# A change to a kernel

A Trainium2 kernel in raw Bass. Each change is traced through the code before it is run; then its result is given, and at the end why.

## The inputs

From the reference program:

~~~python
kernel_name = 'mk_perceiver_d1_seqx_r8_3adc09'
~~~

The reference program's inputs, by name, type and shape:

~~~text
x: float32 [128, 32, 128]
ctx_1024: float32 [128, 257, 128]
mask_Bx1xSxS2_bf0: bool [128, 1, 32, 257]
L0_xattn_wq_w: float32 [128, 128]
L0_xattn_wq_b: float32 [128]
L0_xattn_wk_w: float32 [128, 128]
L0_xattn_wk_b: float32 [128]
L0_xattn_wv_w: float32 [128, 128]
L0_xattn_wv_b: float32 [128]
L0_xattn_wo_w: float32 [128, 128]
L0_xattn_wo_b: float32 [128]
L0_xattn_ln_g: float32 [128]
L0_xattn_ln_b: float32 [128]
L0_attn_Wq: float32 [128, 128]
L0_attn_bq: float32 [128]
L0_attn_Wk: float32 [128, 128]
L0_attn_bk: float32 [128]
L0_attn_Wv: float32 [128, 128]
L0_attn_bv: float32 [128]
L0_attn_Wpos: float32 [128, 128]
L0_attn_Wout: float32 [128, 128]
L0_attn_bout: float32 [128]
L0_attn_u_bias: float32 [16, 8]
L0_attn_v_bias: float32 [16, 8]
L0_attn_ln_gamma: float32 [128]
L0_attn_ln_beta: float32 [128]
L0_ffn_router_w: float32 [128, 8]
L0_ffn_router_b: float32 [8]
L0_ffn_routed_w1: float32 [8, 128, 64]
L0_ffn_routed_w3: float32 [8, 128, 64]
L0_ffn_routed_w2: float32 [8, 64, 128]
L0_ffn_shared_w1: float32 [2, 128, 64]
L0_ffn_shared_w3: float32 [2, 128, 64]
L0_ffn_shared_w2: float32 [2, 64, 128]
~~~

## The kernel

This version passes the check below. Parts that the changes do not touch are left out, as marked.

~~~python
import math
import numpy as np
import concourse.bass as bass
from concourse import mybir
NB, S, D = 128, 32, 128
S2 = 257
ARENA = 13900
HEADS, HD = 16, 8
P = 128
BT = P // S
TILES = NB // BT
GT = 4
PR = 4
SOFT = 2
SOFT0 = 4
AHEADS = 3
HG = P // S
POS = 2 * S - 1
EXPERTS, HID, SHARED = 8, 64, 2
FR, FS = EXPERTS * HID, SHARED * HID
FF = FR + FS
CHUNKS = FF // P
EPS = 1e-5
DK = float(np.float32(np.sqrt(np.float16(HD))) + np.float32(1e-8))
GW = D + 1
OW = 36
WEIGHT_BLOCKS = [
    ("xwq", D), ("xwk", D), ("xwv", D), ("xwo", D),
    ("awq", D), ("awk", D), ("awv", D), ("awp", D), ("awo", D),
    ("xbq", 1), ("xbk", 1), ("xbv", 1), ("abq", 1), ("abk", 1), ("u", 1), ("v", 1), ("gamma", 1), ("beta", 1),
    ("pe", POS), ("ident", P), ("blk32", 32), ("blk128", P), ("head16", HEADS), ("vmask", 32), ("ones4", 4),
    ("batch_row", P), ("batch_tile", TILES), ("lower", EXPERTS * EXPERTS),
    ("w1", FF), ("w3", FF), ("w2", FF), ("router", EXPERTS),
]
ROW_BLOCKS = [("xbv", D), ("xbo", D), ("ln_g", D), ("ln_b", D), ("abv", D), ("abo", D), ("rb", EXPERTS)]
def offsets(blocks):
    at, out = 0, {}
    for name, n in blocks:
        out[name] = (at, n)
        at += n
    return out, at
WEIGHT_AT, WEIGHT_COLS = offsets(WEIGHT_BLOCKS)
ROW_AT, ROW_COLS = offsets(ROW_BLOCKS)
EARLY_COLS = WEIGHT_AT["w1"][0]
EARLY_X = 4
def perceiver_kernel(nc, x, ctx_main, ctx_last, mask, weights, rows, out, pos_scratch, v_scratch):
    f32 = mybir.dt.float32
    ALU = mybir.AluOpType
    ACT = mybir.ActivationFunctionType
    AX = mybir.AxisListType.X
    from contextlib import ExitStack
    ctx = ExitStack()
    with ctx:
        def sb(name, shape, dt=f32):
            return ctx.enter_context(nc.sbuf_tensor(name, shape, dt))
        def sem(name):
            return ctx.enter_context(nc.semaphore(name))
        w_sb = sb("w_sb", [P, WEIGHT_COLS])
        row_sb = sb("row_sb", [P, ROW_COLS])
        def W(name):
            at, n = WEIGHT_AT[name]
            return w_sb[:, at:at + n]
        def ROW(name):
            at, n = ROW_AT[name]
            return row_sb[:, at:at + n]
# ... lines 66 to 82 left out
        def phase():
            at = [0]
            def part(name, shape):
                n = int(np.prod(shape[1:]))
                assert at[0] + n <= ARENA, name
                flat = arena[0:shape[0], at[0]:at[0] + n]
                at[0] += n
                names = [f"d{k}" for k in range(len(shape) - 1)]
                if len(names) == 1:
                    return flat
                return flat.rearrange(f"p ({' '.join(names)}) -> p {' '.join(names)}", **dict(zip(names[1:], shape[2:])))
            return part
# ... lines 95 to 143 left out
        x3t = feed_part("x3t", [P, 2, P])
        lg = feed_part("lg", [P, 2, EXPERTS])
        m8 = feed_part("m8", [P, 2, 8])
        dz = feed_part("dz", [P, 2])
        th = feed_part("th", [P, 2])
# ... lines 149 to 154 left out
        sg = feed_part("sg", [P, 2, FF])
        sgg = feed_part("sgg", [P, 2, FR])
        hh = feed_part("hh", [P, 2, FF])
        ht = feed_part("ht", [P, 2, FF])
        bank = [ctx.enter_context(nc.psum_tensor(f"bank{n}", [P, 512], f32)) for n in range(8)]
# ... lines 160 to 176 left out
        xnt_ps, xnt_done, qk_ps, q_done, k_done, v_ps, v_done = (
            sem(n) for n in ("xnt_ps", "xnt_done", "qk_ps", "q_done", "k_done", "v_ps", "v_done"))
        v_stored = [sem("v_stored0"), sem("v_stored1")]
        qv_done, p_ps, p_done = sem("qv_done"), sem("p_ps"), sem("p_done")
        pos_stored = [sem(f"pos_stored{r}") for r in range(PR)]
        pos_first = [sem(f"pos_first{t}") for t in range(GT)]
        pos_in = [sem("pos_in0"), sem("pos_in1")]
        vrep_in = [sem("vrep_in0"), sem("vrep_in1")]
        kblk_in = [sem("kblk_in0"), sem("kblk_in1")]
        kblk_soft = [sem("kblk_soft0"), sem("kblk_soft1")]
        vblk_done, xb_done, qu_done, s_ps, sc_done, mx_done, z_done, e_done = (
            sem(n) for n in ("vblk_done", "xb_done", "qu_done", "s_ps", "sc_done", "mx_done", "z_done", "e_done"))
        et_ps, et_done, o_ps, rden_done, cn_done, cnt_ps, cnt_done, a_ps, x_att = (
            sem(n) for n in ("et_ps", "et_done", "o_ps", "rden_done", "cn_done", "cnt_ps", "cnt_done", "a_ps", "x_att"))
        st3_done, mv3_done, ve3_done, rs3_done, x3_done = (sem(n) for n in ("st3_done", "mv3_done", "ve3_done", "rs3_done", "x3_done"))
        x3t_ps, x3t_done, ab_ps, ffb_ps, sg_done = (sem(n) for n in ("x3t_ps", "x3t_done", "ab_ps", "ffb_ps", "sg_done"))
        lg_ps, lg_done, m8_done, dz_done, th_done, side_done, share_done, gt_done, eq_done, eql_done, cmp_done, rank_done, gates_done = (
            sem(n) for n in ("lg_ps", "lg_done", "m8_done", "dz_done", "th_done", "side_done", "share_done", "gt_done", "eq_done",
                             "eql_done", "cmp_done", "rank_done", "gates_done"))
        sgg_done, h_done, ht_ps, ht_done, f_ps, x_out = (
            sem(n) for n in ("sgg_done", "h_done", "ht_ps", "ht_done", "f_ps", "x_out"))
        out_stored = [sem("out_stored0"), sem("out_stored1")]
        x_tok = x.rearrange("(t b) s d -> (b s) t d", b=BT)
        out_tok = out.rearrange("(t b) s d -> t (b s) d", b=BT)
        def at(buf, t):
            return buf[:, bass.ds(t, 1), :].rearrange("p o n -> p (o n)")
        def dram_at(ap, t):
            return ap[bass.ds(t, 1)].rearrange("o p n -> (o p) n")
        def pipeline(eng, step, depth, unroll=2, last=0):
            peel = -(-depth // unroll) * unroll
            for i in range(peel):
                step(i, i % unroll, lambda k, i=i: i >= k)
            with eng.Fori(0, (TILES - last - peel) // unroll) as turn:
                for n in range(unroll):
                    step(unroll * turn + (peel + n), n, lambda k: True)
            for i in range(TILES - last, TILES + depth):
                step(i, i % unroll, lambda k, i=i: i - k < TILES)
        def rounds(eng, body, total, ring=2):
            for slot in range(ring):
                body(slot, slot, True)
            with eng.Fori(0, total // ring - 1) as turn:
                for slot in range(ring):
                    body(ring * turn + (ring + slot), slot, False)
        def loads_in(t, slot, n, ring=2):
            return t * (16 // ring * n) + (16 * n - 16 // ring * n * slot)
        def group_in(t, m, n):
            return (t - m) * (2 * n) + 16 * n
        def cap(count):
            return min(count, TILES) if isinstance(count, int) else count
        def is_step(i, n):
            return isinstance(i, int) and i == n
        def load_keys(eng, t, slot, h, signal):
            eng.dma_start(k_blk[HD * h:HD * h + HD, slot, h, :],
                          k_all[HD * h:HD * h + HD, bass.ds(t * P, GT * P)]).then_inc(signal[slot], 16)
# ... lines 231 to 254 left out
            def store_position(i, slot):
                sp.wait_ge(p_done, i + 1 + PR)
                sp.dma_start(pos_scratch[:, bass.ds(i, 1), :].rearrange("b o n -> b (o n)"), pos_st[:, slot, :]).then_inc(pos_stored[slot], 16)
            def load_values(g, slot):
                sp.dma_start(v_rep[:, slot, :, :].rearrange("p b d -> p (b d)"),
                             v_tok[:, :, bass.ds(g * (GT * BT * D), GT * BT * D)].broadcast_to([HG, S, GT * BT * D])).then_inc(vrep_in[slot], 16)
# ... lines 261 to 335 left out
            def spread(t, n, on):
                slot, group, r = n % 2, n // GT, n % GT
                if r == 0:
                    pool.wait_ge(vrep_in[group], group_in(t, n, 1))
                if on(2):
                    pool.wait_ge(o_ps, t - 1)
                pool.tensor_tensor(v_blk[:, slot, :, :, 0:32], v_rep[:, group, BT * r:BT * r + BT, :].rearrange("p b (g n) -> p b g n", g=HG),
                                   W("vmask").unsqueeze(1).unsqueeze(1).broadcast_to([P, BT, HG, 32]), ALU.mult).then_inc(vblk_done, 1)
                pool.tensor_tensor(at(x_all, t), at(x_all, t), ROW("abo"), ALU.add).then_inc(xb_done, 1)
            def load_ahead(t, n):
                slot = (n // GT + 1) % 2
                if n % GT >= SOFT:
                    return
                if n % GT == 0:
                    pool.wait_ge(s_ps, t)
                load_keys(pool, t + (GT - n % GT), slot, HEADS - SOFT + n % GT, kblk_soft)
# ... lines 352 to 365 left out
            def gate(i, slot, on):
                if on(0):
                    pool.wait_ge(ve3_done, i + 1)
                    pool.tensor_tensor(rs3[:, slot:slot + 1], ve3[:, slot:slot + 1], half[:], ALU.pow).then_inc(rs3_done, 1)
                if on(2):
                    pool.wait_ge(sg_done, i - 1)
                    pool.wait_ge(gates_done, i - 1)
                    pool.tensor_tensor(sgg[:, slot, :].rearrange("p (e n) -> p e n", e=EXPERTS), sg[:, slot, 0:FR].rearrange("p (e n) -> p e n", e=EXPERTS),
                                       gates[:, slot, :].unsqueeze(2).broadcast_to([P, EXPERTS, HID]), ALU.mult).then_inc(sgg_done, 1)
            pipeline(pool, gate, 2)
        @block.scalar
        def _(act):
# ... lines 378 to 381 left out
            def cross(i, slot, on):
                if on(0):
                    act.wait_ge(xt_ps, i + 1)
                    act.activation(x1t[:, slot, :], bank[0][:, 0:P], ACT.Copy).then_inc(xt_done, 1)
                    if on(2):
                        act.wait_ge(vs_ps, i - 1)
                    act.wait_ge(g_ps, 2 * i + 1)
                    act.activation(g_sb[:, slot, 0:2, :], bank[2][:, 0:2 * GW].rearrange("p (b n) -> p b n", b=2), ACT.Copy).then_inc(g_done, 1)
                    if on(2):
                        act.wait_ge(c_ps, i - 1)
                    act.wait_ge(qt_ps, i + 1)
                    act.activation(qt[:, slot, :], bank[0][:, P:2 * P], ACT.Identity, bias=xbq_s, scale=1.0 / DK).then_inc(qt_done, 1)
                if on(5):
                    s = (slot + 1) % 2
# ... lines 396 to 398 left out
                    act.wait_ge(xnt_ps, i - 4)
                    act.activation(xnt[:, s, :], bank[7][:, 0:P], ACT.Identity, bias=W("beta"), scale=W("gamma")).then_inc(xnt_done, 1)
                if on(0):
                    act.wait_ge(g_ps, 2 * i + 2)
                    act.activation(g_sb[:, slot, 2:4, :], bank[3][:, 0:2 * GW].rearrange("p (b n) -> p b n", b=2), ACT.Copy).then_inc(g_done, 1)
                if on(5):
                    act.wait_ge(qk_ps, i - 4)
                    act.activation(q_all[:, bass.ds((i - 5) * BT, BT), :].rearrange("p b s -> p (b s)"), bank[7][:, P:2 * P], ACT.Copy).then_inc(q_done, 1)
                    act.activation(k_all[:, bass.ds((i - 5) * P, P)], bank[7][:, 2 * P:3 * P], ACT.Identity, bias=W("abk")).then_inc(k_done, 1)
            pipeline(act, cross, 7)
# ... lines 409 to 411 left out
            def query_position(i, slot):
                act.wait_ge(p_ps, i + 1)
                act.activation(qv[:, slot, :], q_all[:, :, bass.ds(i, 1)].rearrange("p b o -> p (b o)"), ACT.Identity, bias=qv_b).then_inc(qv_done, 1)
# ... lines 415 to 421 left out
            def attend(i, n, on):
                slot, other = n % 2, (n + 1) % 2
                if on(3):
                    act.wait_ge(et_ps, i - 2)
                    if on(5):
                        act.wait_ge(o_ps, i - 4)
                    act.activation(et[:, other, :, :].rearrange("p g n -> p (g n)"), bank[2 + other][:, :], ACT.Copy).then_inc(et_done, 1)
                if on(2):
                    act.wait_ge(z_done, i - 1)
                    if on(4):
                        act.wait_ge(et_ps, i - 3)
                    act.activation(e_sb[:, slot, :], z_sb[:, slot, :], ACT.Exp, scale=1.0 / math.sqrt(HD)).then_inc(e_done, 1)
                if on(4):
                    act.wait_ge(cnt_ps, i - 3)
                    if on(6):
                        act.wait_ge(a_ps, i - 5)
                    act.activation(cnt[:, slot, :], bank[5][:, 0:P], ACT.Copy).then_inc(cnt_done, 1)
                if on(0):
                    if on(2):
                        act.wait_ge(s_ps, i - 1)
                    act.activation(qu[:, slot, :], q_all[:, bass.ds(i * BT, BT), :].rearrange("p b s -> p (b s)"), ACT.Identity, bias=qu_b).then_inc(qu_done, 1)
                r = n % GT
                if 0 < r <= AHEADS and not (isinstance(i, int) and (i < GT or i >= TILES - GT)):
                    if r == 1:
                        act.wait_ge(s_ps, i - 1)
                    load_keys(act, i + (GT - r), (n // GT + 1) % 2, HEADS - SOFT - r, kblk_in)
            pipeline(act, attend, 6, 2 * GT, 2 * GT)
            def feed(i, slot, on):
                if on(0):
                    act.wait_ge(x3t_ps, i + 1)
                    if on(2):
                        act.wait_ge(ffb_ps, i - 1)
                    act.activation(x3t[:, slot, :], bank[6][:, 0:P], ACT.Copy).then_inc(x3t_done, 1)
                if on(2):
                    act.wait_ge(ht_ps, i - 1)
                    if on(4):
                        act.wait_ge(f_ps, i - 3)
                    act.activation(ht[:, slot, 512:FF], bank[2 + 2 * slot][:, 2 * FS:3 * FS], ACT.Copy)
                    act.activation(ht[:, slot, 0:512], bank[3][:, :], ACT.Copy).then_inc(ht_done, 1)
                if on(0):
                    act.wait_ge(dz_done, i + 1)
                    act.activation(th[:, slot:slot + 1], dz[:, slot:slot + 1], ACT.Tanh, scale=0.5).then_inc(th_done, 1)
                    if on(2):
                        act.wait_ge(h_done, i - 1)
                        act.wait_ge(sgg_done, i - 1)
                    act.wait_ge(ab_ps, i + 1)
                    act.activation(sg[:, slot, 0:FR], bank[0][:, :], ACT.Silu)
                    act.wait_ge(ffb_ps, i + 1)
                    act.activation(sg[:, slot, FR:FF], bank[2 + 2 * slot][:, 0:FS], ACT.Silu).then_inc(sg_done, 1)
            pipeline(act, feed, 4)
        @block.vector
        def _(dve):
            dve.wait_ge(weights_in, 32)
            dve.tensor_scalar(xbq_s, W("xbq"), 1.0 / DK, None, ALU.mult).then_inc(cols_set, 1)
            dve.tensor_scalar(xbv_n, W("xbv"), float(S2), None, ALU.mult).then_inc(cols_set, 1)
            dve.tensor_tensor(qu_b, W("abq"), W("u"), ALU.add).then_inc(cols_set, 1)
            dve.tensor_tensor(qv_b, W("abq"), W("v"), ALU.add).then_inc(cols_set, 1)
            dve.tensor_scalar(bk_heads[:], W("blk128"), W("xbk"), None, ALU.mult).then_inc(bk_set, 1)
            dve.wait_ge(pos_keys, 1)
            dve.tensor_tensor(pos_blk[:], bank[1][:, 0:POS].unsqueeze(1).broadcast_to([P, HEADS, POS]),
                              W("head16").unsqueeze(2).broadcast_to([P, HEADS, POS]), ALU.mult).then_inc(pos_blk_set, 1)
            dve.wait_ge(x_in, 16)
            dve.wait_ge(cols_set, 4)
            def moments(slot, src, stat, mv, ve, st_sem, mv_sem, ve_sem, count, scale, eps):
                dve.bn_stats(stat[:, slot, :], src).then_inc(st_sem, 1)
                dve.wait_ge(st_sem, count)
                dve.nop(nofuse=True)
                dve.bn_aggr(mv[:, slot, :], stat[:, slot, :]).then_inc(mv_sem, 1)
                dve.wait_ge(mv_sem, count)
                dve.tensor_scalar(ve[:, slot:slot + 1], mv[:, slot, 1:2], scale, eps, ALU.mult, ALU.add).then_inc(ve_sem, 1)
            def mask_flags():
                dve.wait_ge(mask_in, 16)
                dve.tensor_reduce(flag[:, 0:1], mask_sb[:].bitcast(mybir.dt.int32), AX, ALU.max).then_inc(flag_set, 1)
                dve.wait_ge(flag_set, 1)
                dve.tensor_scalar(flag[:, 1:2], flag[:, 0:1], 0.0, None, ALU.is_gt).then_inc(flag_set, 1)
                dve.wait_ge(flag_set, 2)
                dve.tensor_scalar(flag_tile[:], W("batch_tile"), flag[:, 1:2], None, ALU.mult).then_inc(ftile_set, 1)
            def mask_poison():
                dve.wait_ge(poison_sum, 1)
                dve.tensor_scalar(poison[:], bank[6][:, 0:TILES], -3.0e38, 3.0e38, ALU.mult, ALU.mult).then_inc(poison_set, 1)
                dve.wait_ge(poison_set, 1)
            def cross(i, slot, on):
                other = (slot + 1) % 2
                if on(1):
# ... lines 506 to 508 left out
                    dve.wait_ge(rs1_done, i)
                    dve.tensor_scalar(x1[:, other, :], at(x_all, i - 1), mv1[:, other, 0:1], rs1[:, other:other + 1], ALU.subtract, ALU.mult).then_inc(x1_done, 1)
                if on(6):
                    dve.wait_ge(x_new, i - 5)
# ... lines 513 to 519 left out
                if on(4):
                    dve.wait_ge(y_ps, i - 3)
                    dve.wait_ge(x1b_done, i - 3)
                    dve.scalar_tensor_tensor(y_sb[:, slot, :], bank[6][:, 0:D], poison[:, bass.ds(i - 4, 1)], at(x1b, i - 4),
                                             ALU.add, ALU.add).then_inc(y_done, 1)
                    dve.wait_ge(y_done, i - 3)
                    moments(slot, y_sb[:, slot, :], stn, mvn, ven, stn_done, mvn_done, ven_done, i - 3, 1.0, EPS)
                if on(3):
                    dve.wait_ge(m_ps, i - 2)
                    dve.tensor_tensor(m_sb[:, other, :, :], bank[5][:, 0:BT * 32].rearrange("p (b n) -> p b n", b=BT),
                                      W("blk32").unsqueeze(1).broadcast_to([P, BT, 32]), ALU.mult).then_inc(m_done, 1)
                if on(6):
                    if on(8):
                        dve.wait_ge(xnt_ps, i - 7)
                    dve.wait_ge(rs2_done, i - 5)
                    dve.tensor_scalar(xn[:, slot, :], at(x_all, i - 6), mv2[:, slot, 0:1], rs2[:, slot:slot + 1], ALU.subtract, ALU.mult).then_inc(xn_done, 1)
                if on(7):
                    dve.wait_ge(v_ps, i - 6)
                    if on(9):
                        dve.wait_ge(v_stored[other], loads_in(i - 9, other, 1))
                    dve.tensor_tensor(v_st[:, other, :], bank[6][:, P:2 * P], ROW("abv"), ALU.add).then_inc(v_done, 1)
                if on(2):
                    dve.wait_ge(t_ps, i - 1)
                    for b in range(BT):
                        dve.scalar_tensor_tensor(t_sb[:, slot, b, :], ROW("xbv"), g_sb[:, slot, b, D:GW],
                                                 bank[4][:, b * D:(b + 1) * D], ALU.mult, ALU.add).then_inc(t_done, 1)
                if on(3):
                    dve.wait_ge(c_ps, i - 2)
                    dve.wait_ge(rv_done, i - 2)
                    dve.tensor_tensor(ct_sb[:, other, :], bank[5][:, P:2 * P], rv_sb[:, other, :], ALU.add).then_inc(ct_done, 1)
                if on(2):
                    dve.wait_ge(vs_ps, i - 1)
                    dve.tensor_scalar(vs_sb[:, slot, :], bank[1][:, P:P + BT], xbv_n, None, ALU.add).then_inc(vs_done, 1)
                if on(4):
                    if on(6):
                        dve.wait_ge(fin_mul, i - 5)
                    dve.wait_ge(rsn_done, i - 3)
                    dve.tensor_scalar(yn[:, slot, :], y_sb[:, slot, :], mvn[:, slot, 0:1], rsn[:, slot:slot + 1], ALU.subtract, ALU.mult).then_inc(yn_done, 1)
                if on(2):
                    dve.wait_ge(vs_done, i - 1)
                    dve.wait_ge(r_ps, i - 1)
                    dve.tensor_tensor(rv_sb[:, slot, :].rearrange("p (b s) -> p b s", b=BT), bank[1][:, 0:P].rearrange("p (b s) -> p b s", b=BT),
                                      vs_sb[:, slot, :].unsqueeze(2).broadcast_to([P, BT, S]), ALU.mult).then_inc(rv_done, 1)
                if is_step(i, 2):
                    mask_flags()
            pipeline(dve, cross, 9)
            dve.sem_inc(p_done, PR)
            def keep_positions(i, slot, first):
                dve.wait_ge(p_ps, i + 1 + PR)
                if not first:
                    dve.wait_ge(pos_stored[slot], loads_in(i - PR, slot, 1, PR))
                dve.tensor_copy(pos_st[:, slot, :], bank[slot][:, :]).then_inc(p_done, 1)
            rounds(dve, keep_positions, S, PR)
            def heads(ap):
                return ap.rearrange("p (h j) -> p h j", h=HEADS)
            def attend(i, n, on):
                slot, other = n % 2, (n + 1) % 2
                if on(4):
                    dve.wait_ge(a_ps, i - 3)
                    dve.wait_ge(xb_done, i - 3)
                    dve.tensor_tensor(at(x_all, i - 4), bank[6][:, 0:D], at(x_all, i - 4), ALU.add).then_inc(x_att, 1)
                if on(0):
                    dve.wait_ge(s_ps, i + 1)
                    if isinstance(i, int) and i < GT:
                        dve.wait_ge(pos_first[i], 16)
                    elif n % GT == 0:
                        dve.wait_ge(pos_in[n // GT], group_in(i, n, 1) - (16 if n < GT else 0))
                    dve.tensor_tensor(sc[:, slot, :], bank[slot][:, :], pos_sb[:, n // GT, n % GT, :], ALU.add).then_inc(sc_done, 1)
                if on(0):
                    dve.wait_ge(sc_done, i + 1)
# ... lines 590 to 599 left out
                if on(2):
# ... lines 601 to 603 left out
                    dve.tensor_tensor(cn[:, slot, :].rearrange("p (g h n) -> p g h n", g=HG, h=HG),
                                      bank[4][:, 0:HG * OW].rearrange("p (g n) -> p g n", g=HG)[:, :, 0:32].rearrange("p g (h n) -> p g h n", h=HG),
                                      rden[:, slot, :, :].unsqueeze(3).broadcast_to([P, HG, HG, HD]), ALU.mult).then_inc(cn_done, 1)
            pipeline(dve, attend, 4, 2 * GT)
            def feed(i, slot, on):
                other = (slot + 1) % 2
                L = lg[:, slot, :]
                mine = L.unsqueeze(2).broadcast_to([P, EXPERTS, EXPERTS])
                theirs = L.unsqueeze(1).broadcast_to([P, EXPERTS, EXPERTS])
                if on(5):
                    dve.wait_ge(f_ps, i - 4)
                    dve.tensor_tensor(at(x_all, i - 5), bank[5][:, 0:D], at(x_all, i - 5), ALU.add).then_inc(x_out, 1)
                if on(1):
                    if on(3):
                        dve.wait_ge(x3t_ps, i - 2)
                    dve.wait_ge(rs3_done, i)
                    dve.tensor_scalar(x3[:, other, :], at(x_all, i - 1), mv3[:, other, 0:1], rs3[:, other:other + 1], ALU.subtract, ALU.mult).then_inc(x3_done, 1)
                if on(2):
                    dve.wait_ge(lg_ps, i - 1)
                    dve.tensor_tensor(L, bank[6][:, P:P + EXPERTS], ROW("rb"), ALU.add).then_inc(lg_done, 1)
                if on(3):
                    if on(5):
                        dve.wait_ge(ht_ps, i - 4)
                    dve.wait_ge(sg_done, i - 2)
                    dve.tensor_tensor(hh[:, other, FR:FF], bank[2 + 2 * other][:, FS:2 * FS], sg[:, other, FR:FF], ALU.mult)
                if on(2):
                    dve.wait_ge(lg_done, i - 1)
                    dve.nop(nofuse=True)
                    dve.max(m8[:, slot, :], L).then_inc(m8_done, 1)
                    dve.tensor_tensor(cmp_eq[:, slot], theirs, mine, ALU.is_equal).then_inc(eq_done, 1)
                    dve.wait_ge(m8_done, i - 1)
                    dve.tensor_tensor(dz[:, slot:slot + 1], m8[:, slot, 0:1], m8[:, slot, 1:2], ALU.subtract).then_inc(dz_done, 1)
                    dve.tensor_tensor(cmp_gt[:, slot], theirs, mine, ALU.is_gt).then_inc(gt_done, 1)
                    dve.wait_ge(eq_done, i - 1)
                    dve.tensor_tensor(cmp_eq[:, slot], cmp_eq[:, slot], W("lower").rearrange("p (a b) -> p a b", a=EXPERTS), ALU.mult).then_inc(eql_done, 1)
                if on(3):
                    dve.wait_ge(sgg_done, i - 2)
                    dve.tensor_tensor(hh[:, other, 0:FR], bank[1 + 6 * other][:, :], sgg[:, other, :], ALU.mult).then_inc(h_done, 1)
                if on(2):
                    dve.wait_ge(eql_done, i - 1)
                    dve.wait_ge(gt_done, i - 1)
                    dve.tensor_tensor(cmp_gt[:, slot], cmp_gt[:, slot], cmp_eq[:, slot], ALU.add).then_inc(cmp_done, 1)
                if on(0):
                    if is_step(i, 0):
                        dve.wait_ge(x_att, TILES)
                    dve.bn_stats(st3[:, slot, :], at(x_all, i)).then_inc(st3_done, 1)
                if on(2):
                    dve.wait_ge(cmp_done, i - 1)
                    dve.tensor_reduce(rank[:, slot, :], cmp_gt[:, slot], AX, ALU.add).then_inc(rank_done, 1)
                if on(0):
                    dve.wait_ge(st3_done, i + 1)
                    dve.nop(nofuse=True)
                    dve.bn_aggr(mv3[:, slot, :], st3[:, slot, :]).then_inc(mv3_done, 1)
                if on(2):
                    dve.wait_ge(rank_done, i - 1)
                    dve.tensor_scalar(side[:, slot, :], rank[:, slot, :], -1.0, 0.5, ALU.mult, ALU.add).then_inc(side_done, 1)
                if on(0):
                    if on(2):
                        dve.wait_ge(rs3_done, i - 1)
                    dve.wait_ge(mv3_done, i + 1)
                    dve.tensor_scalar(ve3[:, slot:slot + 1], mv3[:, slot, 1:2], 1.0, EPS, ALU.mult, ALU.add).then_inc(ve3_done, 1)
                if on(2):
                    dve.wait_ge(side_done, i - 1)
                    dve.wait_ge(th_done, i - 1)
                    dve.tensor_scalar(share[:, slot, :], side[:, slot, :], th[:, slot:slot + 1], 0.5, ALU.mult, ALU.add).then_inc(share_done, 1)
                    dve.wait_ge(share_done, i - 1)
                    if on(4):
                        dve.wait_ge(sgg_done, i - 3)
                    dve.scalar_tensor_tensor(gates[:, slot, :], rank[:, slot, :], 2.0, share[:, slot, :], ALU.is_lt, ALU.mult).then_inc(gates_done, 1)
            pipeline(dve, feed, 5)
        @block.tensor
        def _(pe):
            pe.wait_ge(weights_in, 32)
            mm = nc.tensor.matmul
            ident = W("ident")
            mm(bank[1][:, 0:POS], W("awp"), W("pe"), start=True, stop=True).then_inc(pos_keys, 1)
            pe.wait_ge(pos_blk_set, 1)
            pe.wait_ge(bk_set, 1)
            def cross(j, slot, on):
                other = (slot + 1) % 2
                def gram(half):
                    g = bank[2 + half]
                    for n in range(2):
                        b = 2 * half + n
                        o = g[:, n * GW:(n + 1) * GW]
                        mm(o, c_sb[:, slot, b, 0, 0:D], c_sb[:, slot, b, 0, :], start=True, stop=False)
                        mm(o, c_sb[:, slot, b, 1, 0:D], c_sb[:, slot, b, 1, :], start=False, stop=False)
                        last = mm(o, cl_sb[:, slot, b, 0:D], cl_sb[:, slot, b, :], start=False, stop=True)
                    last.then_inc(g_ps, 1)
                if on(0):
                    pe.wait_ge(x1_done, j + 1)
                    nc.tensor.transpose(bank[0][:, 0:P], x1[:, slot, :], ident).then_inc(xt_ps, 1)
                    pe.wait_ge(ctx_in[slot], loads_in(j, slot, 2))
                    gram(0)
                    pe.wait_ge(xt_done, j + 1)
                    mm(bank[0][:, P:2 * P], W("xwq"), x1t[:, slot, :], start=True, stop=True).then_inc(qt_ps, 1)
                if on(5):
                    if on(6):
                        pe.wait_ge(k_done, j - 5)
                    pe.wait_ge(xn_done, j - 4)
                    nc.tensor.transpose(bank[7][:, 0:P], xn[:, other, :], ident).then_inc(xnt_ps, 1)
                if on(2):
                    if on(6):
                        pe.wait_ge(v_done, j - 5)
                    if is_step(j, 2):
                        pe.wait_ge(ftile_set, 1)
                        mm(bank[6][:, 0:TILES], W("batch_row"), flag_tile[:], start=True, stop=True).then_inc(poison_sum, 1)
                        pe.wait_ge(poison_set, 1)
                    pe.wait_ge(ct_done, j - 1)
# ... lines 713 to 737 left out
                if on(0):
                    for b in range(BT):
                        if b % 2 == 0:
                            pe.wait_ge(g_done, 2 * j + 1 + b // 2)
                        last = mm(bank[4][:, b * D:(b + 1) * D], g_sb[:, slot, b, 0:D], W("xwv"), start=True, stop=True)
                    last.then_inc(t_ps, 1)
                    mm(bank[1][:, P:P + BT], W("xwv"), g_sb[:, slot, :, D], start=True, stop=True).then_inc(vs_ps, 1)
                if on(1):
                    pe.wait_ge(m_done, j)
                    pe.nop(nofuse=True)
                    for b in range(BT):
                        for g in range(HG):
                            r = slice(32 * g, 32 * g + 32)
                            last = mm(bank[5][r, P + S * b:P + S * b + S], m_sb[r, other, b, :], qt[r, other, S * b:S * b + S], start=True, stop=True)
                    last.then_inc(c_ps, 1)
            pipeline(pe, cross, 5)
            pe.sem_inc(p_ps, PR)
# ... lines 755 to 765 left out
            def attend(j, n, on):
                slot, other = n % 2, (n + 1) % 2
                if on(0):
# ... lines 769 to 776 left out
                    for b in range(BT):
                        last = mm(bank[slot][S * b:S * b + S, :].rearrange("p (h j) -> p h j", h=HEADS), qu[:, slot, S * b:S * b + S],
                                  k_blk[:, n // GT, :, P * (n % GT) + S * b:P * (n % GT) + S * b + S], start=True, stop=True)
                    last.then_inc(s_ps, 1)
                if on(3):
                    pe.wait_ge(cn_done, j - 2)
                    if on(4):
                        pe.wait_ge(cnt_done, j - 3)
                    nc.tensor.transpose(bank[5][:, 0:P], cn[:, other, :], ident).then_inc(cnt_ps, 1)
                if on(2):
                    pe.wait_ge(et_done, j - 1)
# ... lines 788 to 790 left out
                    for g in range(HG):
                        for b in range(BT):
                            last = mm(bank[4][S * b:S * b + S, g * OW:(g + 1) * OW], et[:, slot, g, S * b:S * b + S],
                                      v_blk[:, slot, b, g, :], start=True, stop=True)
                    last.then_inc(o_ps, 1)
                if on(3):
                    pe.wait_ge(cnt_done, j - 2)
                    if on(4):
                        pe.wait_ge(x_att, j - 3)
                    mm(bank[6][:, 0:D], cnt[:, other, :], W("awo"), start=True, stop=True).then_inc(a_ps, 1)
                if on(1):
                    pe.wait_ge(e_done, j)
                    if on(3):
                        pe.wait_ge(et_done, j - 2)
                    for g in range(HG):
                        last = nc.tensor.transpose(bank[2 + other][:, g * P:(g + 1) * P], e_sb[:, other, g * P:(g + 1) * P], ident)
                    last.then_inc(et_ps, 1)
            pipeline(pe, attend, 3, 2 * GT)
            pe.wait_ge(x_att, TILES)
            pe.wait_ge(late_weights_in, 16)
            def feed(j, slot, on):
                if on(0):
                    pe.wait_ge(x3_done, j + 1)
                    if on(1):
                        pe.wait_ge(lg_done, j)
                    nc.tensor.transpose(bank[6][:, 0:P], x3[:, slot, :], ident).then_inc(x3t_ps, 1)
                if on(2):
                    pe.wait_ge(h_done, j - 1)
                    if on(3):
                        pe.wait_ge(ht_done, j - 2)
                    for c in range(CHUNKS):
                        o = bank[3][:, c * P:(c + 1) * P] if c < 4 else bank[2 + 2 * slot][:, 2 * FS:3 * FS]
                        last = nc.tensor.transpose(o, hh[:, slot, c * P:(c + 1) * P], ident)
                    last.then_inc(ht_ps, 1)
                if on(0):
                    pe.wait_ge(x3t_done, j + 1)
                    mm(bank[6][:, P:P + EXPERTS], x3t[:, slot, :], W("router"), start=True, stop=True).then_inc(lg_ps, 1)
                    if on(1):
                        pe.wait_ge(sg_done, j)
                    mm(bank[0][:, :], x3t[:, slot, :], W("w1")[:, 0:FR], start=True, stop=True).then_inc(ab_ps, 1)
                    mm(bank[1 + 6 * slot][:, :], x3t[:, slot, :], W("w3")[:, 0:FR], start=True, stop=True)
                    if on(2):
                        pe.wait_ge(ht_done, j - 1)
                    mm(bank[2 + 2 * slot][:, 0:FS], x3t[:, slot, :], W("w1")[:, FR:FF], start=True, stop=True)
                    mm(bank[2 + 2 * slot][:, FS:2 * FS], x3t[:, slot, :], W("w3")[:, FR:FF], start=True, stop=True).then_inc(ffb_ps, 1)
                if on(2):
                    pe.wait_ge(ht_done, j - 1)
                    if on(3):
                        pe.wait_ge(x_out, j - 2)
                    for c in range(CHUNKS):
                        last = mm(bank[5][:, 0:D], ht[:, slot, c * P:(c + 1) * P], W("w2")[:, c * D:(c + 1) * D],
                                  start=(c == 0), stop=(c == CHUNKS - 1))
                    last.then_inc(f_ps, 1)
            pipeline(pe, feed, 2)
def position_table():
    pos = np.arange(S, dtype=np.float32)[:, None]
    div = np.exp(np.arange(0, D, 2, dtype=np.float32) * np.float32(-math.log(10000.0) / D)).astype(np.float32)
    ang = pos * div
    plus = np.stack([np.sin(ang), np.cos(ang)], axis=-1).reshape(S, D)
    minus = np.stack([np.sin(-ang), np.cos(-ang)], axis=-1).reshape(S, D)
    return np.concatenate([plus[::-1], minus[1:]], axis=0).astype(np.float32)
def shape_tables():
    p = np.arange(P)
    f = lambda a: np.ascontiguousarray(a, dtype=np.float32)
    e = np.arange(EXPERTS)
    return {
        "pe": f(position_table().T),
        "ident": f(np.eye(P)),
        "blk32": f((p[:, None] % 32) // HD == np.arange(32)[None] // HD),
        "blk128": f(p[:, None] // HD == p[None] // HD),
        "head16": f(p[:, None] // HD == np.arange(HEADS)[None]),
        "vmask": f(p[:, None] // S == np.arange(32)[None] // HD),
        "ones4": f(p[:, None] // S == np.arange(4)[None]),
        "batch_row": f(p[:, None] % BT == p[None] // S),
        "batch_tile": f(p[:, None] // BT == np.arange(TILES)[None]),
        "lower": f(np.broadcast_to((e[None, :] < e[:, None]).reshape(1, -1), (P, EXPERTS * EXPERTS))),
    }
def kernel(**inputs):
    import concourse.bacc as bacc
    from concourse.bass_utils import run_bass_kernel_spmd
    a = {k: np.asarray(v) for k, v in inputs.items()}
    X, A, F = "L0_xattn_", "L0_attn_", "L0_ffn_"
    def experts(name):
        return np.concatenate([a[F + "routed_" + name].transpose(1, 0, 2).reshape(D, FR),
                               a[F + "shared_" + name].transpose(1, 0, 2).reshape(D, FS)], axis=1)
    w2 = np.concatenate([a[F + "routed_w2"].reshape(FR, D), a[F + "shared_w2"].reshape(FS, D)], axis=0)
    col = lambda name: a[name].reshape(P, 1)
    parts = {
        "xwq": a[X + "wq_w"].T, "xwk": a[X + "wk_w"].T, "xwv": a[X + "wv_w"].T, "xwo": a[X + "wo_w"].T,
        "awq": a[A + "Wq"].T, "awk": a[A + "Wk"].T, "awv": a[A + "Wv"].T, "awp": a[A + "Wpos"].T, "awo": a[A + "Wout"].T,
        "w1": experts("w1"), "w3": experts("w3"),
        "w2": w2.reshape(CHUNKS, P, D).transpose(1, 0, 2).reshape(P, FF), "router": a[F + "router_w"],
        "xbq": col(X + "wq_b"), "xbk": col(X + "wk_b"), "xbv": col(X + "wv_b"), "abq": col(A + "bq"), "abk": col(A + "bk"),
        "u": col(A + "u_bias"), "v": col(A + "v_bias"), "gamma": col(A + "ln_gamma"), "beta": col(A + "ln_beta"),
        **shape_tables(),
    }
    weights = np.ascontiguousarray(np.concatenate([parts[n] for n, _ in WEIGHT_BLOCKS], axis=1))
    vectors = {"xbv": a[X + "wv_b"], "xbo": a[X + "wo_b"], "ln_g": a[X + "ln_g"], "ln_b": a[X + "ln_b"],
               "abv": a[A + "bv"], "abo": a[A + "bout"], "rb": a[F + "router_b"]}
    rows = np.ascontiguousarray(np.concatenate([vectors[n] for n, _ in ROW_BLOCKS]))
    c = a["ctx_1024"]
    ctx_main = np.ascontiguousarray(c[:, :2 * P].reshape(TILES, BT, 2, P, D).transpose(0, 3, 1, 2, 4))
    ctx_last = np.ascontiguousarray(c[:, 2 * P].reshape(TILES, BT, D))
    mask = np.ascontiguousarray(a["mask_Bx1xSxS2_bf0"]).reshape(NB, S * S2)
    arrays = {"in_x": np.ascontiguousarray(a["x"]), "in_ctx_main": ctx_main, "in_ctx_last": ctx_last,
              "in_mask": mask, "in_weights": weights, "in_rows": rows}
    nc = bacc.Bacc("TRN2", target_bir_lowering=False, num_devices=1)
    f32 = mybir.dt.float32
    args = [nc.dram_tensor(n, v.shape, mybir.dt.from_np(v.dtype), kind="ExternalInput").ap() for n, v in arrays.items()]
    out = nc.dram_tensor("out_x", (NB, S, D), f32, kind="ExternalOutput").ap()
    pos_scratch = nc.dram_tensor("pos_scratch", (NB, S, HEADS * S), f32, kind="Internal").ap()
    v_scratch = nc.dram_tensor("v_scratch", (S, TILES, BT, D), f32, kind="Internal").ap()
# ... lines 903 to 906 left out
~~~

## The check

Each version is built for the chip and then run in the instruction-level simulator with its race detector on. The run must end, and the outputs must be finite and agree with the reference within bounds. A version can fail by a data race, a semaphore race, a deadlock, NaN or inf, wrong values, a read of memory that it has not written, or a refusal by the build. The simulator fills memory that was never written with NaN and refuses most reads of bytes that still belong to an earlier tile.

## Change 1, to the kernel above

~~~diff
--- before.py
+++ after.py
@@ -20,6 +20,7 @@
 FR, FS = EXPERTS * HID, SHARED * HID
 FF = FR + FS
 CHUNKS = FF // P
+SW = EXPERTS + 2 * FS
 EPS = 1e-5
 DK = float(np.float32(np.sqrt(np.float16(HD))) + np.float32(1e-8))
 GW = D + 1
@@ -30,7 +31,7 @@
     ("xbq", 1), ("xbk", 1), ("xbv", 1), ("abq", 1), ("abk", 1), ("u", 1), ("v", 1), ("gamma", 1), ("beta", 1),
     ("pe", POS), ("ident", P), ("blk32", 32), ("blk128", P), ("head16", HEADS), ("vmask", 32), ("ones4", 4),
     ("batch_row", P), ("batch_tile", TILES), ("lower", EXPERTS * EXPERTS),
-    ("w1", FF), ("w3", FF), ("w2", FF), ("router", EXPERTS),
+    ("w1", FR), ("w3", FR), ("shared", SW), ("w2", FF),
 ]
 ROW_BLOCKS = [("xbv", D), ("xbo", D), ("ln_g", D), ("ln_b", D), ("abv", D), ("abo", D), ("rb", EXPERTS)]
 def offsets(blocks):
@@ -189,9 +190,10 @@
         et_ps, et_done, o_ps, rden_done, cn_done, cnt_ps, cnt_done, a_ps, x_att = (
             sem(n) for n in ("et_ps", "et_done", "o_ps", "rden_done", "cn_done", "cnt_ps", "cnt_done", "a_ps", "x_att"))
         st3_done, mv3_done, ve3_done, rs3_done, x3_done = (sem(n) for n in ("st3_done", "mv3_done", "ve3_done", "rs3_done", "x3_done"))
-        x3t_ps, x3t_done, ab_ps, ffb_ps, sg_done = (sem(n) for n in ("x3t_ps", "x3t_done", "ab_ps", "ffb_ps", "sg_done"))
-        lg_ps, lg_done, m8_done, dz_done, th_done, side_done, share_done, gt_done, eq_done, eql_done, cmp_done, rank_done, gates_done = (
-            sem(n) for n in ("lg_ps", "lg_done", "m8_done", "dz_done", "th_done", "side_done", "share_done", "gt_done", "eq_done",
+        x3t_ps, x3t_done, shared_ps, w1_ps, w3_ps, sg_done = (
+            sem(n) for n in ("x3t_ps", "x3t_done", "shared_ps", "w1_ps", "w3_ps", "sg_done"))
+        lg_done, m8_done, dz_done, th_done, side_done, share_done, gt_done, eq_done, eql_done, cmp_done, rank_done, gates_done = (
+            sem(n) for n in ("lg_done", "m8_done", "dz_done", "th_done", "side_done", "share_done", "gt_done", "eq_done",
                              "eql_done", "cmp_done", "rank_done", "gates_done"))
         sgg_done, h_done, ht_ps, ht_done, f_ps, x_out = (
             sem(n) for n in ("sgg_done", "h_done", "ht_ps", "ht_done", "f_ps", "x_out"))
@@ -447,28 +449,29 @@
                     load_keys(act, i + (GT - r), (n // GT + 1) % 2, HEADS - SOFT - r, kblk_in)
             pipeline(act, attend, 6, 2 * GT, 2 * GT)
             def feed(i, slot, on):
+                other = (slot + 1) % 2
+                if on(3):
+                    act.wait_ge(ht_ps, i - 2)
+                    if on(5):
+                        act.wait_ge(f_ps, i - 4)
+                    act.activation(ht[:, other, 0:512], bank[3][:, :], ACT.Copy)
+                    act.activation(ht[:, other, 512:FF], bank[6][:, P:2 * P], ACT.Copy).then_inc(ht_done, 1)
+                if on(1):
+                    if on(3):
+                        act.wait_ge(h_done, i - 2)
+                        act.wait_ge(sgg_done, i - 2)
+                    act.wait_ge(shared_ps, i)
+                    act.activation(sg[:, other, FR:FF], bank[2 + 2 * other][:, EXPERTS:EXPERTS + FS], ACT.Silu)
+                    act.wait_ge(dz_done, i)
+                    act.activation(th[:, other:other + 1], dz[:, other:other + 1], ACT.Tanh, scale=0.5).then_inc(th_done, 1)
+                    act.wait_ge(w1_ps, i)
+                    act.activation(sg[:, other, 0:FR], bank[0][:, :], ACT.Silu).then_inc(sg_done, 1)
                 if on(0):
                     act.wait_ge(x3t_ps, i + 1)
                     if on(2):
-                        act.wait_ge(ffb_ps, i - 1)
+                        act.wait_ge(w3_ps, i - 1)
                     act.activation(x3t[:, slot, :], bank[6][:, 0:P], ACT.Copy).then_inc(x3t_done, 1)
-                if on(2):
-                    act.wait_ge(ht_ps, i - 1)
-                    if on(4):
-                        act.wait_ge(f_ps, i - 3)
-                    act.activation(ht[:, slot, 512:FF], bank[2 + 2 * slot][:, 2 * FS:3 * FS], ACT.Copy)
-                    act.activation(ht[:, slot, 0:512], bank[3][:, :], ACT.Copy).then_inc(ht_done, 1)
-                if on(0):
-                    act.wait_ge(dz_done, i + 1)
-                    act.activation(th[:, slot:slot + 1], dz[:, slot:slot + 1], ACT.Tanh, scale=0.5).then_inc(th_done, 1)
-                    if on(2):
-                        act.wait_ge(h_done, i - 1)
-                        act.wait_ge(sgg_done, i - 1)
-                    act.wait_ge(ab_ps, i + 1)
-                    act.activation(sg[:, slot, 0:FR], bank[0][:, :], ACT.Silu)
-                    act.wait_ge(ffb_ps, i + 1)
-                    act.activation(sg[:, slot, FR:FF], bank[2 + 2 * slot][:, 0:FS], ACT.Silu).then_inc(sg_done, 1)
-            pipeline(act, feed, 4)
+            pipeline(act, feed, 5)
         @block.vector
         def _(dve):
             dve.wait_ge(weights_in, 32)
@@ -619,13 +622,13 @@
                     dve.wait_ge(rs3_done, i)
                     dve.tensor_scalar(x3[:, other, :], at(x_all, i - 1), mv3[:, other, 0:1], rs3[:, other:other + 1], ALU.subtract, ALU.mult).then_inc(x3_done, 1)
                 if on(2):
-                    dve.wait_ge(lg_ps, i - 1)
-                    dve.tensor_tensor(L, bank[6][:, P:P + EXPERTS], ROW("rb"), ALU.add).then_inc(lg_done, 1)
+                    dve.wait_ge(shared_ps, i - 1)
+                    dve.tensor_tensor(L, bank[2 + 2 * slot][:, 0:EXPERTS], ROW("rb"), ALU.add).then_inc(lg_done, 1)
                 if on(3):
                     if on(5):
                         dve.wait_ge(ht_ps, i - 4)
                     dve.wait_ge(sg_done, i - 2)
-                    dve.tensor_tensor(hh[:, other, FR:FF], bank[2 + 2 * other][:, FS:2 * FS], sg[:, other, FR:FF], ALU.mult)
+                    dve.tensor_tensor(hh[:, other, FR:FF], bank[2 + 2 * other][:, EXPERTS + FS:SW], sg[:, other, FR:FF], ALU.mult)
                 if on(2):
                     dve.wait_ge(lg_done, i - 1)
                     dve.nop(nofuse=True)
@@ -637,6 +640,7 @@
                     dve.wait_ge(eq_done, i - 1)
                     dve.tensor_tensor(cmp_eq[:, slot], cmp_eq[:, slot], W("lower").rearrange("p (a b) -> p a b", a=EXPERTS), ALU.mult).then_inc(eql_done, 1)
                 if on(3):
+                    dve.wait_ge(w3_ps, i - 2)
                     dve.wait_ge(sgg_done, i - 2)
                     dve.tensor_tensor(hh[:, other, 0:FR], bank[1 + 6 * other][:, :], sgg[:, other, :], ALU.mult).then_inc(h_done, 1)
                 if on(2):
@@ -809,39 +813,38 @@
             pe.wait_ge(x_att, TILES)
             pe.wait_ge(late_weights_in, 16)
             def feed(j, slot, on):
+                other = (slot + 1) % 2
+                if on(3):
+                    pe.wait_ge(h_done, j - 2)
+                    if on(4):
+                        pe.wait_ge(ht_done, j - 3)
+                    for c in range(4):
+                        nc.tensor.transpose(bank[3][:, c * P:(c + 1) * P], hh[:, other, c * P:(c + 1) * P], ident)
+                if on(1):
+                    pe.wait_ge(x3t_done, cap(j))
+                if on(3):
+                    nc.tensor.transpose(bank[6][:, P:2 * P], hh[:, other, 4 * P:FF], ident).then_inc(ht_ps, 1)
+                if on(1):
+                    if on(3):
+                        pe.wait_ge(h_done, j - 2)
+                    mm(bank[2 + 2 * other][:, 0:SW], x3t[:, other, :], W("shared"), start=True, stop=True).then_inc(shared_ps, 1)
+                    if on(2):
+                        pe.wait_ge(sg_done, j - 1)
+                    mm(bank[0][:, :], x3t[:, other, :], W("w1"), start=True, stop=True).then_inc(w1_ps, 1)
+                    mm(bank[1 + 6 * other][:, :], x3t[:, other, :], W("w3"), start=True, stop=True).then_inc(w3_ps, 1)
+                if on(3):
+                    pe.wait_ge(ht_done, j - 2)
                 if on(0):
                     pe.wait_ge(x3_done, j + 1)
-                    if on(1):
-                        pe.wait_ge(lg_done, j)
                     nc.tensor.transpose(bank[6][:, 0:P], x3[:, slot, :], ident).then_inc(x3t_ps, 1)
-                if on(2):
-                    pe.wait_ge(h_done, j - 1)
-                    if on(3):
-                        pe.wait_ge(ht_done, j - 2)
+                if on(3):
+                    if on(4):
+                        pe.wait_ge(x_out, j - 3)
                     for c in range(CHUNKS):
-                        o = bank[3][:, c * P:(c + 1) * P] if c < 4 else bank[2 + 2 * slot][:, 2 * FS:3 * FS]
-                        last = nc.tensor.transpose(o, hh[:, slot, c * P:(c + 1) * P], ident)
-                    last.then_inc(ht_ps, 1)
-                if on(0):
-                    pe.wait_ge(x3t_done, j + 1)
-                    mm(bank[6][:, P:P + EXPERTS], x3t[:, slot, :], W("router"), start=True, stop=True).then_inc(lg_ps, 1)
-                    if on(1):
-                        pe.wait_ge(sg_done, j)
-                    mm(bank[0][:, :], x3t[:, slot, :], W("w1")[:, 0:FR], start=True, stop=True).then_inc(ab_ps, 1)
-                    mm(bank[1 + 6 * slot][:, :], x3t[:, slot, :], W("w3")[:, 0:FR], start=True, stop=True)
-                    if on(2):
-                        pe.wait_ge(ht_done, j - 1)
-                    mm(bank[2 + 2 * slot][:, 0:FS], x3t[:, slot, :], W("w1")[:, FR:FF], start=True, stop=True)
-                    mm(bank[2 + 2 * slot][:, FS:2 * FS], x3t[:, slot, :], W("w3")[:, FR:FF], start=True, stop=True).then_inc(ffb_ps, 1)
-                if on(2):
-                    pe.wait_ge(ht_done, j - 1)
-                    if on(3):
-                        pe.wait_ge(x_out, j - 2)
-                    for c in range(CHUNKS):
-                        last = mm(bank[5][:, 0:D], ht[:, slot, c * P:(c + 1) * P], W("w2")[:, c * D:(c + 1) * D],
+                        last = mm(bank[5][:, 0:D], ht[:, other, c * P:(c + 1) * P], W("w2")[:, c * D:(c + 1) * D],
                                   start=(c == 0), stop=(c == CHUNKS - 1))
                     last.then_inc(f_ps, 1)
-            pipeline(pe, feed, 2)
+            pipeline(pe, feed, 3)
 def position_table():
     pos = np.arange(S, dtype=np.float32)[:, None]
     div = np.exp(np.arange(0, D, 2, dtype=np.float32) * np.float32(-math.log(10000.0) / D)).astype(np.float32)
@@ -870,16 +873,17 @@
     from concourse.bass_utils import run_bass_kernel_spmd
     a = {k: np.asarray(v) for k, v in inputs.items()}
     X, A, F = "L0_xattn_", "L0_attn_", "L0_ffn_"
-    def experts(name):
-        return np.concatenate([a[F + "routed_" + name].transpose(1, 0, 2).reshape(D, FR),
-                               a[F + "shared_" + name].transpose(1, 0, 2).reshape(D, FS)], axis=1)
+    def routed(name):
+        return a[F + "routed_" + name].transpose(1, 0, 2).reshape(D, FR)
+    def shared(name):
+        return a[F + "shared_" + name].transpose(1, 0, 2).reshape(D, FS)
     w2 = np.concatenate([a[F + "routed_w2"].reshape(FR, D), a[F + "shared_w2"].reshape(FS, D)], axis=0)
     col = lambda name: a[name].reshape(P, 1)
     parts = {
         "xwq": a[X + "wq_w"].T, "xwk": a[X + "wk_w"].T, "xwv": a[X + "wv_w"].T, "xwo": a[X + "wo_w"].T,
         "awq": a[A + "Wq"].T, "awk": a[A + "Wk"].T, "awv": a[A + "Wv"].T, "awp": a[A + "Wpos"].T, "awo": a[A + "Wout"].T,
-        "w1": experts("w1"), "w3": experts("w3"),
-        "w2": w2.reshape(CHUNKS, P, D).transpose(1, 0, 2).reshape(P, FF), "router": a[F + "router_w"],
+        "w1": routed("w1"), "w3": routed("w3"), "shared": np.concatenate([a[F + "router_w"], shared("w1"), shared("w3")], axis=1),
+        "w2": w2.reshape(CHUNKS, P, D).transpose(1, 0, 2).reshape(P, FF),
         "xbq": col(X + "wq_b"), "xbk": col(X + "wk_b"), "xbv": col(X + "wv_b"), "abq": col(A + "bq"), "abk": col(A + "bk"),
         "u": col(A + "u_bias"), "v": col(A + "v_bias"), "gamma": col(A + "ln_gamma"), "beta": col(A + "ln_beta"),
         **shape_tables(),
~~~

### Trace

1. The diff, hunk by hunk.
- `SW = EXPERTS + 2 * FS` = 264.
- Weight blocks: w1 and w3 shrink to 512 columns, "shared" (264) is new, "router" goes.
- Semaphores: `lg_ps`, `ab_ps`, `ffb_ps` go; `shared_ps`, `w1_ps`, `w3_ps` come.
- ACT feed: tile offsets become 3 (ht), 1 (sg, th), 0 (x3t); depth 5; banks 3, 6, 2/4, 0.
- DVE feed: logits come from bank 2+2*slot columns 0:8; the shared gate from columns 136:264; a `w3_ps` wait is added.
- PE feed: offsets 3, 1, 0, 3; depth 3; the fifth hidden chunk goes to bank 6 columns P:2P.
- Host: `routed`, `shared` and the concatenated block.

2. Weights. The late part was 640*3+8 = 1928 columns and is 512+512+264+640 = 1928. It still begins at "w1", so `EARLY_COLS` holds. "shared" is router 0:8, w1 8:136, w3 136:264, matching the slices read. A 264-column fp32 output fits one 512-column bank. The fifth chunk is the shared hidden and meets the fifth w2 chunk. Layout agrees.

3. Loop edges, TILES = 32. PE: peel 4, 14 turns, tail 32 to 34. At j=32 it does shared/w1/w3 of tile 31 and chunks of tile 29; at j=34, tile 31. ACT: peel 6, 13 turns, tail 32 to 36; ht of tile 31 at i=34. DVE: `f_ps` 32 at i=36, met by PE j=34. `cap(j)` at j=32 asks for 32, which ACT reaches at i=31. At j=33 and 34 that wait is absent, but 32 has already been seen. Each semaphore gets 32 increments.

4. Does PE overwrite a bank early? At PE step 10 (slot 0, other 1):
- bank 3 gets tile 7 after `h_done` 8 and `ht_done` 7, so tile 6 was copied out.
- bank 6 P:2P gets tile 7 after `x3t_done` 10, so ACT has finished tile 9 in columns 0:P.
- bank 4 gets tile 9 after `h_done` 8. Tile 7's logits, Silu and product reads all precede that count.
- bank 0 gets tile 9 after `sg_done` 9 (tile 8 read).
- bank 7 gets tile 9 after `h_done` 8.
- bank 6 0:P gets tile 10 after `ht_done` 8, so ACT's read of P:2P for tile 7 has ended.
- bank 5 gets tile 7 after `x_out` 7.
PE writes against readers are closed on whole banks. The removed `lg_done` wait guarded bank 6, where the logits no longer lie.

5. SBUF reuse. x3t[slot] of tile 10 waits `w3_ps` 9, tile 8's last matmul; its shared and w1 matmuls come earlier on PE, whose matmuls complete in program order. sg of tile 9 waits `h_done` 8 and `sgg_done` 8, covering both readers of tile 7. The same `sgg_done` implies tile 7's gates and share are done, so th is free. ht of tile 7 waits `f_ps` 6 (tile 5). hh of tile 7 waits `ht_ps` 6 (tile 5), and that increment rides on the last of five transposes. sgg of tile 8 on Pool waits `sg_done` 9, which lies behind `h_done` 7. No unordered reuse remains in SBUF.

6. Is there a cycle? ACT step 10 needs `ht_ps` 8 and `shared_ps` 10 (PE step 10), `dz_done` 10 (DVE step 11), `w1_ps` 10, then `x3t_ps` 11 (end of PE step 10). PE step 10 needs `h_done` 8 (DVE step 10), `x3t_done` 10 and `sg_done` 9 (ACT step 9), `ht_done` 8 (start of ACT step 10), `x3_done` 11 (early in DVE step 11) and `x_out` 7 (start of DVE step 11).
DVE step 11 reaches dz after `f_ps` 7 (PE step 9), `rs3_done` 11 (Pool step 10), `shared_ps` 10 and `sg_done` 9. None needs the later part of ACT step 10. Its product needs `w3_ps` 9 and `sgg_done` 9: Pool step 10, with gates of tile 8 from DVE step 10. Those gates need `th_done` 9 from ACT step 9, which needs `dz_done` 9, earlier in DVE step 10. Every arrow points back, so no hang.

7. First trips. j=0 only transposes x3 tile 0 after `x_att` 32, with the attend phase's readers finished. ACT i=0 copies it. j=1 waits `x3t_done` 1 and writes bank 2, 0 and 1; nothing of the new banks is read before it is written.

8. Two readers of one bank. Does anything separate ACT's and DVE's reads of the mixed bank? PE signals `shared_ps` once for all 264 columns. ACT step i: `act.wait_ge(shared_ps, i)`, then `act.activation(sg[:, other, FR:FF], bank[2 + 2 * other][:, EXPERTS:EXPERTS + FS], ACT.Silu)`. DVE, for the same tile one step later: `dve.wait_ge(shared_ps, i - 1)`, then `dve.tensor_tensor(L, bank[2 + 2 * slot][:, 0:EXPERTS], ...)`.
For tile 0, ACT at i=1 and DVE at i=2 both wait `shared_ps` 1 and read bank 2 on all 128 partitions. ACT's `dz_done` wait, which would imply the logits read is over, stands after the Silu. DVE's `sg_done` 1 wait is only needed for tile 0 at i=3, after the logits read. The waits DVE meets before it at i=2 are `rs3_done` 2 and earlier ones, none downstream of the Silu. So neither read is ordered against the other, for every tile.

9. Did the earlier layout have that pair? Logits lay in bank 6 and were written after `x3t_done`; the next transpose into bank 6 waited `lg_done`, so ACT and DVE never met there. The printed banks of cross and attend each have one reading engine. In the old bank 2/4, DVE read after `sg_done`. The pair is new. The Trainium skill's PSUM page says two engines on one bank and quadrant at once raise a collision, reads against reads included, even on disjoint columns, and that colliding readers mostly get wrong data.

10. Weighing. Values, layout, counts, reuse, PE writes and progress all close. The one open fault is step 8: an unordered ScalarE read and VectorE read of banks 2 and 4, present from tile 0. It is a bank conflict by the chip's rule. What stays uncertain is whether the race detector treats two reads as a conflict; if it counts only pairs with a write, nothing else stops the version. The forecast leans to a data race of the PSUM bank kind, without much margin.

Verdict before the run: it fails with a data race (chance of passing: 45 in 100).

### Result

The version failed with a data race.

~~~text
PsumBankConflict: PSUM bank conflict (core 0): Activation READ(bank2) and the earlier DVE READ(bank2) both use PSUM bank 2, partitions 0-31, and nothing orders them: the earlier instruction is DVE instruction #947 and engine Activation is only synchronized with DVE instructions through #942.
Prior Instruction I-2882 : DVE TensorTensor wait:S[shared_ps]>=1 out=[dt.float32@arena_set+532:[[13900, 128], [1, 8]]] in=[dt.float32@bank2_set:[[512, 128], [1, 8]], dt.float32@row_sb_set+768:[[776, 128], [1, 8]]] op=AluOpType.add  update:S[lg_done]++1
Current Instruction I-1623 : ACT Activation wait:S[shared_ps]>=1 out=[dt.float32@arena_set+1400:[[13900, 128], [1, 128]]] in=[dt.float32@bank2_set+8:[[512, 128], [1, 128]], 0, 1, 0] func=ActivationFunctionType.Silu 
~~~

## Trying a fix

Step 8 found it: the message's DVE TensorTensor #947 is the logits read, I-1623 the shared Silu, both on bank 2 after `shared_ps` 1, ACT synchronized only through #942. The Silu needs `dz_done` first; a DVE wait on `sg_done` there would close a cycle.

~~~diff
--- before.py
+++ after.py
@@ -462,6 +462,6 @@
                         act.wait_ge(sgg_done, i - 2)
                     act.wait_ge(shared_ps, i)
+                    act.wait_ge(dz_done, i)
                     act.activation(sg[:, other, FR:FF], bank[2 + 2 * other][:, EXPERTS:EXPERTS + FS], ACT.Silu)
-                    act.wait_ge(dz_done, i)
                     act.activation(th[:, other:other + 1], dz[:, other:other + 1], ACT.Tanh, scale=0.5).then_inc(th_done, 1)
                     act.wait_ge(w1_ps, i)
~~~

`dz_done` i follows the same tile's logits read on DVE through `lg_done` and `m8_done`, so the Silu now comes after it in banks 2 and 4. DVE's gate read still waits for `sg_done`. The moved Silu signals nothing before `sg_done`, which already lay behind `dz_done`, so no cycle or count is new. Other feed banks have one reading engine each. A second fault hidden in left-out lines is the main risk, and a small one. Chance of passing: 90 in 100.

The patched version passed the check.

The pass confirms that `dz_done` before the Silu orders the two bank reads without a deadlock in the simulator; the patched version was not run on a chip. It cures the fault and keeps the merged block. It gives up the Silu's overlap with DVE's steps from the logits read to the `dz` subtraction; a wait for `lg_done` i would end at the logits read. The printed code shows no second place to mend.

## Why change 1 failed

The deciding rule is in the message and in the Trainium skill's PSUM page: two engines on one bank and quadrant collide, two reads on disjoint columns included. On a chip an overlap in time raises the error and mostly corrupts the reads (not run).

Before the change the logits matmul into bank 6 followed `x3t_done`, and the next transpose there waited for `lg_done`, so ACT and DVE never met in it.

The trace in hindsight. The forecast was right, and step 8 decided it, with `dz_done` standing after the Silu. The counts recomputed in steps 2 to 7 hold, among them 1928 late columns, 14 and 13 loop turns, and the waits of PE step 10. Step 10 left open whether the detector treats two reads as a conflict; the message settles that it does. The pass of the patched version agrees with steps 3 to 7 as far as the simulator goes. Step 9 kept to the printed banks of `cross` and `attend`, parts of which are left out, and the verdict did not rest on them.

To carry over. When different engines read one PSUM bank in the same 32-partition quadrant, check that something orders the readers against each other, even where both only read and their columns are disjoint. A wait that would order them counts only if it stands before the read.
